# A change to a kernel

A Trainium2 kernel in Tile for eight cores. Each change is traced through the code before it is run; then its result is given, and at the end why.

## The inputs

From the reference program:

~~~python
kernel_name = 'mk_seq_preln_d1_jaxref_r4_e393f2'
~~~

The reference program's inputs, by name, type and shape, before any split over the cores:

~~~text
L0_attn_x: bfloat16 [32, 512, 256]
L0_attn_W_dq: bfloat16 [64, 256]
L0_attn_W_uq: bfloat16 [256, 64]
L0_attn_W_dkv: bfloat16 [64, 256]
L0_attn_W_uk: bfloat16 [256, 64]
L0_attn_W_uv: bfloat16 [256, 64]
L0_attn_W_o: bfloat16 [256, 256]
L0_ffn_weight: bfloat16 [256, 256]
L0_ffn_aux_weight1: bfloat16 [256, 256]
L0_ffn_aux_weight2: bfloat16 [256, 256]
L0_ffn_bias: bfloat16 [256]
~~~

## The kernel

This version passes the check below. Lines that stand in the diff are not repeated here, as marked.

~~~python
# ... lines 1 to 3 stand in the diff
AF = mybir.ActivationFunctionType
AX = mybir.AxisListType
F16, F32, BF16 = dt.float16, dt.float32, dt.bfloat16
NB, T, C, NH, HD, KVL = 4, 512, 256, 16, 16, 64
NEG = -60000.0
# ... lines 9 to 292 stand in the diff
~~~

## The check

Each version is built for the chip and then run in the instruction-level simulator with its race detector on. The run must end, and the outputs must be finite and agree with the reference within bounds. A version can fail by a data race, a semaphore race, a deadlock, NaN or inf, wrong values, a read of memory that it has not written, or a refusal by the build. The simulator fills memory that was never written with NaN and refuses most reads of bytes that still belong to an earlier tile. Tile gives a tile its slot at its first write; tiles of one tag take their slots in the order in which the code first writes them, while other ready work may be reordered; a deadlock over slots is found when the kernel is built. The race detector takes semaphore waits and drains, with what follows from them, as order. Queue order serves between TensorE's matmuls and transposes, except in the row-tile case below; on another engine it does not order a compute instruction's write after an earlier compute instruction's read, whatever the distance. It also counts as data races, when nothing orders them, two engines on one PSUM bank and 32-partition quadrant, reads included; two matmuls from different row tiles of one tiling mode into one bank and quadrant; and two Pool instructions in which different Q7 cores both read or both write the same 16 partitions, the cores being counted from each operand's start partition. A wait on an engine's compute instruction covers its earlier compute instructions. Most reads of SBUF or PSUM bytes last written under another tensor's name are refused, padding included.

## Change 1, to the kernel above

~~~diff
--- before.py
+++ after.py
@@ -1,3 +1,5 @@
+from collections import defaultdict
+from contextlib import ExitStack
 from concourse import mybir
 dt = mybir.dt
 ALU = mybir.AluOpType
@@ -9,284 +11,419 @@
 EPS = 1e-5
 def input_shard_spec():
     return {"L0_attn_x": (("core_a", "core_b", "hbm"), None, None)}
+LAG = 10
+NG = 6
+NQ = 4 * NB
 def kernel(tc, ins, outs):
+    with ExitStack() as es:
+        body(tc, ins, outs, es)
+def body(tc, ins, outs, es):
     nc = tc.nc
     out = outs[0]
     x = ins["L0_attn_x"]
-    with (
-        tc.sbuf_pool(name="cst", bufs=1) as cst,
-        tc.sbuf_pool(name="per", bufs=1) as per,
-        tc.sbuf_pool(name="wk", bufs=2) as wk,
-        tc.sbuf_pool(name="pt", bufs=3) as ptp,
-        tc.psum_pool(name="pmisc", bufs=2) as pmisc,
-        tc.psum_pool(name="psc", bufs=2) as psc,
-        tc.psum_pool(name="pst", bufs=2) as pst,
-    ):
-        xs = per.tile([128, NB, 4, C], BF16, name="xs")
-        for b in range(NB):
-            nc.sync.dma_start(out=xs[:, b], in_=x[b].rearrange("(j p) c -> p j c", p=128))
-        def load2(name, ap):
-            n, m = ap.shape
-            t = cst.tile([128, n // 128, m], BF16, name=name)
-            nc.scalar.dma_start(out=t[:], in_=ap.rearrange("(k p) m -> p k m", p=128))
-            return t
-        wdq = cst.tile([64, C], BF16, name="wdq")
-        nc.scalar.dma_start(out=wdq[:], in_=ins["L0_attn_W_dq"][:, :])
-        wuq = load2("wuq", ins["L0_attn_W_uq"])
-        wuk = load2("wuk", ins["L0_attn_W_uk"])
-        wdkv = cst.tile([64, C], BF16, name="wdkv")
-        nc.scalar.dma_start(out=wdkv[:], in_=ins["L0_attn_W_dkv"][:, :])
-        wuv = load2("wuv", ins["L0_attn_W_uv"])
-        wo = load2("wo", ins["L0_attn_W_o"])
-        w1 = load2("w1", ins["L0_ffn_weight"])
-        w2 = load2("w2", ins["L0_ffn_aux_weight1"])
-        w3 = load2("w3", ins["L0_ffn_aux_weight2"])
-        biast = cst.tile([128, C], BF16, name="biast")
-        nc.vector.memset(biast[:], 0.0)
-        nc.scalar.dma_start(out=biast[0:1, :], in_=ins["L0_ffn_bias"].rearrange("(o c) -> o c", o=1))
-        onesf = cst.tile([128, 512], F16, name="onesf")
-        nc.gpsimd.memset(onesf[:], 1.0)
-        ident = cst.tile([128, 128], F16, name="ident")
-        nc.gpsimd.affine_select(out=ident[:], in_=onesf[:, 0:128], pattern=[[1, 128]], base=0,
-                                channel_multiplier=-1, compare_op=ALU.is_equal, fill=0.0)
-        identb = cst.tile([128, 128], BF16, name="identb")
-        nc.vector.tensor_copy(out=identb[:], in_=ident[:])
-        bsel = cst.tile([128, 128], BF16, name="bsel")
-        nc.vector.memset(bsel[:], 0.0)
-        nc.vector.memset(bsel[0:1, :], 1.0)
-        zer = cst.tile([128, 512], F16, name="zer")
-        nc.vector.memset(zer[:], 0.0)
-        sel = cst.tile([128, 4, 128], F16, name="sel")
-        mskc = cst.tile([128, 4, 128], F16, name="mskc")
+    ET = mybir.EngineType
+    cst = es.enter_context(tc.sbuf_pool(name="cst", bufs=1))
+    per = es.enter_context(tc.sbuf_pool(name="per", bufs=1))
+    wk = es.enter_context(tc.sbuf_pool(name="wk", bufs=2))
+    ptp = es.enter_context(tc.sbuf_pool(name="pt", bufs=8))
+    psc = es.enter_context(tc.psum_pool(name="psc", bufs=2))
+    pst = es.enter_context(tc.psum_pool(name="pst", bufs=4))
+    es.enter_context(tc.manual_schedule(engines={ET.PE, ET.Activation, ET.DVE, ET.Pool, ET.SP}))
+    def pm(shape, dtype, name):
+        return pst.tile(shape, dtype, name=name, tag="b")
+    xs = per.tile([128, NB, 4, C], BF16, name="xs")
+    def load_x(b):
+        nc.sync.dma_start(out=xs[:, b], in_=x[b].rearrange("(j p) c -> p j c", p=128))
+    def load2(name, key):
+        ap = ins[key]
+        n, m = ap.shape
+        t = cst.tile([128, n // 128, m], BF16, name=name)
+        nc.sync.dma_start(out=t[:], in_=ap.rearrange("(k p) m -> p k m", p=128))
+        return t
+    wuq = load2("wuq", "L0_attn_W_uq")
+    wdq = cst.tile([64, C], BF16, name="wdq")
+    nc.sync.dma_start(out=wdq[:], in_=ins["L0_attn_W_dq"][:, :])
+    load_x(0)
+    wuk = load2("wuk", "L0_attn_W_uk")
+    wdkv = cst.tile([64, C], BF16, name="wdkv")
+    nc.sync.dma_start(out=wdkv[:], in_=ins["L0_attn_W_dkv"][:, :])
+    warm = cst.tile([128, 1], F32, name="warm")
+    nc.vector.memset(warm[:], 0.0)
+    nc.scalar.activation(out=warm[:], in_=warm[:], func=AF.Exp)
+    onesb = cst.tile([128, 128], BF16, name="onesb")
+    nc.vector.memset(onesb[:], 1.0)
+    onesf = cst.tile([128, 512], F16, name="onesf")
+    nc.vector.memset(onesf[:], 1.0)
+    negf = cst.tile([32, 512], F16, name="negf")
+    nc.vector.memset(negf[:], NEG)
+    zer = cst.tile([128, 32], F16, name="zer")
+    nc.vector.memset(zer[:], 0.0)
+    mhalf = cst.tile([128, 4], F32, name="mhalf")
+    nc.vector.memset(mhalf[:], -0.5)
+    bsel = cst.tile([128, 128], BF16, name="bsel")
+    nc.vector.memset(bsel[:], 0.0)
+    nc.vector.memset(bsel[0:1, :], 1.0)
+    biast = cst.tile([128, C], BF16, name="biast")
+    nc.vector.memset(biast[:], 0.0)
+    def select(out, in_, pattern, base, cm, op, fill):
+        nc.gpsimd.affine_select(out=out, in_=in_, pattern=pattern, base=base, channel_multiplier=cm,
+                                compare_op=op, fill=fill)
+    identb = cst.tile([128, 128], BF16, name="identb")
+    select(identb[:], onesb[:], [[1, 128]], 0, -1, ALU.is_equal, 0.0)
+    ident = cst.tile([128, 128], F16, name="ident")
+    select(ident[:], onesf[:, 0:128], [[1, 128]], 0, -1, ALU.is_equal, 0.0)
+    cq = cst.tile([32, 512], F16, name="cq")
+    ck = cst.tile([32, 512], F16, name="ck")
+    qPs = [per.tile([128, 4, T], F16, name=f"qP{u}") for u in range(2)]
+    kPs = [per.tile([128, 4, T], F16, name=f"kP{u}") for u in range(2)]
+    def code_rows(u):
+        for dst, src in ((qPs[u], cq), (kPs[u], ck)):
+            for r in range(4):
+                nc.sync.dma_start(out=dst[32 * r + 16:32 * r + 32],
+                                  in_=src[16:32, None, :].broadcast_to([16, 4, T]))
+    select(cq[:], onesf[0:32], [[1, 512]], 512, -32, ALU.is_ge, 0.0)
+    select(cq[:], cq[:], [[-1, 512]], -481, 32, ALU.is_ge, 0.0)
+    select(ck[:], negf[:], [[1, 512]], 480, -32, ALU.is_ge, 0.0)
+    select(ck[:], ck[:], [[0, 512]], -31, 1, ALU.not_equal, 1.0)
+    code_rows(0)
+    sel = cst.tile([128, 4, 128], F16, name="sel")
+    tri = cst.tile([128, 32], F16, name="tri")
+    triT = cst.tile([128, 32], F16, name="triT")
+    def fine_codes():
         for r in range(4):
             rs = slice(32 * r, 32 * r + 32)
-            nc.gpsimd.affine_select(out=sel[rs], in_=onesf[rs].rearrange("p (i t) -> p i t", i=4),
-                                    pattern=[[-32, 4], [1, 128]], base=0, channel_multiplier=-1,
-                                    compare_op=ALU.is_equal, fill=0.0)
-            nc.gpsimd.affine_select(out=mskc[rs], in_=zer[rs].rearrange("p (i t) -> p i t", i=4),
-                                    pattern=[[32, 4], [-1, 128]], base=0, channel_multiplier=1,
-                                    compare_op=ALU.is_ge, fill=NEG)
-        mskt = cst.tile([128, 4, 128], F16, name="mskt")
+            select(sel[rs], onesf[rs].rearrange("p (i t) -> p i t", i=4), [[-32, 4], [1, 128]], 0, -1,
+                   ALU.is_equal, 0.0)
+            select(tri[rs], zer[rs], [[-1, 32]], 0, 1, ALU.is_ge, NEG)
+    def fine_codes_t():
         for r in range(4):
             rs = slice(32 * r, 32 * r + 32)
-            nc.gpsimd.affine_select(out=mskt[rs], in_=zer[rs].rearrange("p (i t) -> p i t", i=4),
-                                    pattern=[[-32, 4], [1, 128]], base=0, channel_multiplier=-1,
-                                    compare_op=ALU.is_ge, fill=NEG)
-        onesrow = cst.tile([128, 1], F32, name="onesrow")
-        nc.vector.memset(onesrow[:], 0.0)
-        onec = cst.tile([128, 1], F32, name="onec")
-        nc.vector.memset(onec[:], 1.0)
-        for r in range(4):
-            rs = slice(32 * r, 32 * r + 32)
-            nc.gpsimd.affine_select(out=onesrow[rs], in_=onec[rs], pattern=[[1, 1]], base=16,
-                                    channel_multiplier=-1, compare_op=ALU.is_equal, fill=0.0)
-        mhalf = cst.tile([128, 4], F32, name="mhalf")
-        nc.vector.memset(mhalf[:], -0.5)
-        def pm(shape, dtype, name):
-            return pmisc.tile(shape, dtype, name=name, tag="m")
-        def transp(src, kin, name):
-            n = src.shape[2] // 128
-            t = cst.tile([128, n, kin * 128], BF16, name=name)
-            for a in range(n):
-                p = pm([128, kin, 128], BF16, "tp")
-                for k in range(kin):
-                    nc.tensor.transpose(p[:, k], src[:, k, a * 128:(a + 1) * 128], identb[:])
-                nc.vector.tensor_copy(out=t[:, a], in_=p[:].rearrange("p k m -> p (k m)"))
-            return t
-        wuqT = cst.tile([64, C], BF16, name="wuqT")
-        p = pm([64, 2, 128], BF16, "tp")
-        for k in range(2):
-            nc.tensor.transpose(p[:, k], wuq[:, k], identb[:])
-        nc.vector.tensor_copy(out=wuqT[:], in_=p[:].rearrange("p k m -> p (k m)"))
-        WQ = cst.tile([128, 2, NH, 32], F16, name="WQ")
-        WK = cst.tile([128, 2, NH, 32], F16, name="WK")
-        WV = cst.tile([128, 2, C], F16, name="WV")
-        nc.vector.memset(WQ[:], 0.0)
-        nc.vector.memset(WK[:], 0.0)
+            select(triT[rs], zer[rs], [[1, 32]], 0, -1, ALU.is_ge, NEG)
+    wuqT = cst.tile([64, C], BF16, name="wuqT")
+    WQ = cst.tile([128, 2, C], F16, name="WQ")
+    WK = cst.tile([128, 2, C], F16, name="WK")
+    WV = cst.tile([128, 2, C], F16, name="WV")
+    WF = cst.tile([128, 2, C], F16, name="WF")
+    AqT = cst.tile([128, 2, C], F16, name="AqT")
+    keffT = cst.tile([64, C], F16, name="keffT")
+    veff = cst.tile([64, C], F16, name="veff")
+    def transp2(src, dst):
+        p = pm([128, 2, 2, 128], BF16, "tp")
+        for a in range(2):
+            for k in range(2):
+                nc.tensor.transpose(p[:, a, k], src[:, k, a * 128:(a + 1) * 128], identb[:])
+        nc.scalar.copy(out=dst[:], in_=p[:].rearrange("p a k m -> p a (k m)"))
+    def two_halves(dst, lhs, rhs):
         p = pm([128, 2, C], F32, "wp")
         for k in range(2):
-            nc.tensor.matmul(p[:, k], lhsT=wdq[:, k * 128:(k + 1) * 128], rhs=wuqT[:], start=True, stop=True)
-        nc.vector.tensor_scalar(out=WQ[:, :, :, 0:16], in0=p[:].rearrange("p k (h d) -> p k h d", h=NH),
-                                scalar1=0.25, scalar2=None, op0=ALU.mult)
-        AqT = cst.tile([128, 2, C], F16, name="AqT")
-        p = pm([128, 2, C], F32, "wp")
-        for k in range(2):
-            nc.tensor.matmul(p[:, k], lhsT=wuqT[:, k * 128:(k + 1) * 128], rhs=wdq[:], start=True, stop=True)
-        nc.vector.tensor_copy(out=AqT[:], in_=p[:])
+            nc.tensor.matmul(p[:, k], lhsT=lhs[:, k * 128:(k + 1) * 128], rhs=rhs[:], start=True, stop=True)
+        return p
+    def contract(lhs, rhs):
         p = pm([64, C], F32, "wp")
         for k in range(2):
-            nc.tensor.matmul(p[:], lhsT=wuk[:, k], rhs=AqT[:, k], start=(k == 0), stop=(k == 1))
-        keffT = cst.tile([64, C], F16, name="keffT")
-        nc.vector.tensor_copy(out=keffT[:], in_=p[:])
+            nc.tensor.matmul(p[:], lhsT=lhs[:, k], rhs=rhs[:, k], start=(k == 0), stop=(k == 1))
+        return p
+    def full(lhs, rhs):
         p = pm([128, 2, C], F32, "wp")
+        for m in range(2):
+            for k in range(2):
+                nc.tensor.matmul(p[:, m], lhsT=lhs[:, k, m * 128:(m + 1) * 128], rhs=rhs[:, k],
+                                 start=(k == 0), stop=(k == 1))
+        return p
+    def ln_stats(src, j, mv, nm):
+        st = wk.tile([128, 6], F32, name="st" + nm)
+        nc.vector.bn_stats(out=st[:], in_=src[:, j])
+        nc.vector.bn_aggr(out=mv[:, j], in_=st[:])
+    def ln_rstd(mv, nm, js=slice(0, 4)):
+        rs = wk.tile([128, 4], F32, name="rs" + nm)
+        nc.gpsimd.tensor_scalar(out=rs[:, js], in0=mv[:, js, 1], scalar1=EPS, scalar2=None, op0=ALU.add)
+        nc.gpsimd.tensor_tensor(out=rs[:, js], in0=rs[:, js], in1=mhalf[:, js], op=ALU.pow)
+        return rs
+    def ln_apply(eng, xn, src, j, mv, rs):
+        eng.tensor_scalar(out=xn[:, j], in0=src[:, j], scalar1=mv[:, j, 0:1],
+                          scalar2=rs[:, j:j + 1], op0=ALU.subtract, op1=ALU.mult)
+    def ln_transpose(xn, xnT, copy):
+        pT = pm([128, 2, T], F16, "xT")
+        for j in range(4):
+            for k in range(2):
+                nc.tensor.transpose(pT[:, k, j * 128:(j + 1) * 128], xn[:, j, k * 128:(k + 1) * 128], ident[:])
+        copy(out=xnT[:], in_=pT[:])
+    state = {}
+    def a_alloc(b):
+        state[b] = dict(
+            qP=qPs[b % 2], kP=kPs[b % 2],
+            mv=wk.tile([128, 4, 2], F32, name="mv1"),
+            xn=wk.tile([128, 4, C], F16, name="xn1"),
+            xnT=wk.tile([128, 2, T], F16, name="xnT1"),
+            u={"q": wk.tile([128, 2, T], F16, name="qU"), "k": wk.tile([128, 2, T], F16, name="kU")},
+            V=wk.tile([128, 4, NH, 17], F16, name="V"),
+            x2=wk.tile([128, 4, C], F32, name="x2"),
+        )
+        nc.gpsimd.memset(state[b]["V"][:, :, :, 16:17], 1.0)
+        return state[b]
+    def a_proj(b, which, a, copy):
+        s = state[b]
+        u = s["u"][which]
+        dst = s["qP"] if which == "q" else s["kP"]
+        W = WQ if which == "q" else WK
+        p = pm([128, T], F32, "pj")
         for k in range(2):
-            nc.tensor.matmul(p[:, k], lhsT=wdkv[:, k * 128:(k + 1) * 128], rhs=keffT[:], start=True, stop=True)
-        nc.vector.tensor_copy(out=WK[:, :, :, 0:16], in_=p[:].rearrange("p k (h d) -> p k h d", h=NH))
-        woT = transp(wo, 2, "woT")
-        p = pm([64, C], F32, "wp")
-        for k in range(2):
-            nc.tensor.matmul(p[:], lhsT=wuv[:, k], rhs=woT[:, k], start=(k == 0), stop=(k == 1))
-        veff = cst.tile([64, C], F16, name="veff")
-        nc.vector.tensor_copy(out=veff[:], in_=p[:])
-        p = pm([128, 2, C], F32, "wp")
-        for k in range(2):
-            nc.tensor.matmul(p[:, k], lhsT=wdkv[:, k * 128:(k + 1) * 128], rhs=veff[:], start=True, stop=True)
-        nc.vector.tensor_copy(out=WV[:], in_=p[:])
-        def fold_ffn():
-            w1T = transp(w1, 2, "w1T")
-            W12T = cst.tile([128, 2, C], F16, name="W12T")
-            p = pm([128, 2, C], F32, "wp")
-            for m in range(2):
-                for k in range(2):
-                    nc.tensor.matmul(p[:, m], lhsT=w2[:, k, m * 128:(m + 1) * 128], rhs=w1T[:, k],
-                                     start=(k == 0), stop=(k == 1))
-            nc.vector.tensor_copy(out=W12T[:], in_=p[:])
-            WF = cst.tile([128, 2, C], F16, name="WF")
-            p = pm([128, 2, C], F32, "wp")
-            for m in range(2):
-                for k in range(2):
-                    nc.tensor.matmul(p[:, m], lhsT=W12T[:, k, m * 128:(m + 1) * 128], rhs=w3[:, k],
-                                     start=(k == 0), stop=(k == 1))
-            nc.vector.tensor_copy(out=WF[:], in_=p[:])
-            return WF
-        def layernorm(src, name):
-            st = wk.tile([128, 4, 6], F32, name="st" + name)
-            mv = wk.tile([128, 4, 2], F32, name="mv" + name)
+            nc.tensor.matmul(p[:], lhsT=W[:, k, a * 128:(a + 1) * 128], rhs=s["xnT"][:, k],
+                             start=(k == 0), stop=(k == 1))
+        copy(out=u[:, a], in_=p[:])
+        for q in range(2):
+            for r in range(4):
+                nc.sync.dma_start(out=dst[32 * r:32 * r + 16, 2 * a + q, :],
+                                  in_=u[64 * q + 16 * r:64 * q + 16 * r + 16, a, :])
+    def a_v(b, s2):
+        s = state[b]
+        p = pm([128, 2, C], F32, "pj")
+        for i in range(2):
+            st = 2 * s2 + i
+            for k in range(2):
+                nc.tensor.matmul(p[:, i], lhsT=s["xnT"][:, k, st * 128:(st + 1) * 128], rhs=WV[:, k],
+                                 start=(k == 0), stop=(k == 1))
+        nc.scalar.copy(out=s["V"][:, 2 * s2:2 * s2 + 2, :, 0:16], in_=p[:].rearrange("p s (h d) -> p s h d", h=NH))
+    def score(p, b, r, g, j):
+        qP, kP = state[b]["qP"], state[b]["kP"]
+        rs = slice(32 * r, 32 * r + 32)
+        kr = slice(32 * r, 32 * r + 31)
+        yield lambda: nc.tensor.matmul(p[:], lhsT=qP[kr, g, j * 128:(j + 1) * 128], rhs=kP[kr, g, 0:(j + 1) * 128],
+                                       start=True, stop=False, tile_position=(32 * r, 0))
+        for i in range(4):
+            c0 = j * 128 + 32 * i
+            yield lambda i=i, c0=c0: nc.tensor.matmul(p[:, c0:c0 + 32], lhsT=sel[rs, i], rhs=tri[rs],
+                                                      start=False, stop=(i == 3), tile_position=(32 * r, 0))
+    def reduce_max(out, in_):
+        nc.vector.tensor_reduce(out=out, in_=in_, axis=AX.X, op=ALU.max, negate=True)
+    def b_unit(n, k, nM):
+        b, g = divmod(n, 4)
+        p = psc.tile([128, 2, T], F32, name="sc")
+        if k < 4:
+            j, r0 = 3 - k // 2, 2 * (k % 2)
+            w = 128 * (j + 1)
+            ls = [list(score(p[:, h, 0:w], b, r0 + h, g, j)) for h in range(2)]
+            return ls, lambda: reduce_max(nM[:, r0:r0 + 2, j], p[:, :, 0:w])
+        j = 5 - k
+        w = 128 * (j + 1)
+        ls = [sum((list(score(p[:, h, i * w:(i + 1) * w], b, 2 * h + i, g, j)) for i in range(2)), [])
+              for h in range(2)]
+        return ls, lambda: reduce_max(nM[:, :, j].rearrange("p (h i) -> p h i", h=2),
+                                      p[:, :, 0:2 * w].rearrange("p h (i w) -> p h i w", i=2))
+    def b_finish(n, nM):
+        b, g = divmod(n, 4)
+        pT = pm([16, 128], F16, "mT")
+        nc.tensor.transpose(pT[:], nM[:].rearrange("p r j -> p (r j)"), ident[:])
+        mT = wk.tile([16, 128], F16, name="mTs")
+        nc.scalar.copy(out=mT[:], in_=pT[:])
+        for r in range(4):
+            nc.sync.dma_start(out=state[b]["qP"][32 * r + 31:32 * r + 32, g, :].rearrange("p (j t) -> p j t", j=4),
+                              in_=mT[4 * r:4 * r + 4, :])
+    UNITS = (((0, 0),), ((1, 0), (3, 384)), ((2, 0),))
+    def score_t(p, b, unit, r, g):
+        qP, kP = state[b]["qP"], state[b]["kP"]
+        rs = slice(32 * r, 32 * r + 32)
+        for i, off in unit:
+            w = T - i * 128
+            yield lambda i=i, off=off, w=w: nc.tensor.matmul(
+                p[:, off:off + w], lhsT=kP[rs, g, i * 128:(i + 1) * 128], rhs=qP[rs, g, i * 128:T],
+                start=True, stop=False, tile_position=(32 * r, 0))
+            for c in range(4):
+                c0 = off + 32 * c
+                yield lambda c=c, c0=c0: nc.tensor.matmul(
+                    p[:, c0:c0 + 32], lhsT=sel[rs, c], rhs=triT[rs],
+                    start=False, stop=(c == 3), tile_position=(32 * r, 0))
+    def c_unit(n, ui, r, heads):
+        b, g = divmod(n, 4)
+        unit = UNITS[ui]
+        p = pm([128, T], F32, "st")
+        tot = unit[-1][1] + T - unit[-1][0] * 128
+        e = ptp.tile([128, tot], F16, name=f"e{ui}")
+        for i, off in unit:
+            heads[r][i] = (e, off)
+        return list(score_t(p, b, unit, r, g)), lambda: nc.scalar.activation(out=e[:], in_=p[:, 0:tot], func=AF.Exp)
+    def pv(n, heads, po, rr):
+        b, g = divmod(n, 4)
+        V = state[b]["V"]
+        for r in rr:
             for j in range(4):
-                nc.vector.bn_stats(out=st[:, j], in_=src[:, j])
-                nc.vector.bn_aggr(out=mv[:, j], in_=st[:, j])
-            rs = wk.tile([128, 4], F32, name="rs" + name)
-            nm = wk.tile([128, 4], F32, name="nm" + name)
-            nc.gpsimd.tensor_scalar(out=rs[:], in0=mv[:, :, 1], scalar1=EPS, scalar2=None, op0=ALU.add)
-            nc.gpsimd.tensor_tensor(out=rs[:], in0=rs[:], in1=mhalf[:], op=ALU.pow)
-            nc.gpsimd.tensor_scalar(out=nm[:], in0=mv[:, :, 0], scalar1=-1.0, scalar2=None, op0=ALU.mult)
-            xn = wk.tile([128, 4, C], F16, name="xn" + name)
-            for j in range(4):
-                nc.gpsimd.tensor_scalar(out=xn[:, j], in0=src[:, j], scalar1=nm[:, j:j + 1],
-                                        scalar2=rs[:, j:j + 1], op0=ALU.add, op1=ALU.mult)
-            xnT = wk.tile([128, 2, T], F16, name="xnT" + name)
-            pT = pm([128, 2, T], F16, "xT")
-            for j in range(4):
-                for k in range(2):
-                    nc.tensor.transpose(pT[:, k, j * 128:(j + 1) * 128], xn[:, j, k * 128:(k + 1) * 128], ident[:])
-            nc.vector.tensor_copy(out=xnT[:], in_=pT[:])
-            return xnT
-        def stage_a(b):
-            xnT = layernorm(xs[:, b], "1")
-            qT = wk.tile([128, 4, T], F16, name="qT")
-            kT = wk.tile([128, 4, T], F16, name="kT")
-            for g in range(4):
-                p = pm([128, T], F32, "pj")
-                for k in range(2):
-                    nc.tensor.matmul(p[:], lhsT=WQ[:, k, 4 * g:4 * g + 4, :].rearrange("p h d -> p (h d)"),
-                                     rhs=xnT[:, k], start=(k == 0), stop=(k == 1))
-                nc.scalar.copy(out=qT[:, g], in_=p[:])
-                p = pm([128, T], F32, "pj")
-                for k in range(2):
-                    nc.tensor.matmul(p[:], lhsT=WK[:, k, 4 * g:4 * g + 4, :].rearrange("p h d -> p (h d)"),
-                                     rhs=xnT[:, k], start=(k == 0), stop=(k == 1))
-                nc.vector.tensor_scalar(out=kT[:, g], in0=p[:], scalar1=onesrow[:, 0:1], scalar2=None, op0=ALU.add)
-            V = wk.tile([128, 4, NH, 17], F16, name="V")
-            nc.gpsimd.memset(V[:, :, :, 16:17], 1.0)
-            for s2 in range(2):
-                p = pm([128, 2, C], F32, "pj")
-                for s in range(2):
-                    st = 2 * s2 + s
-                    for k in range(2):
-                        nc.tensor.matmul(p[:, s], lhsT=xnT[:, k, st * 128:(st + 1) * 128], rhs=WV[:, k],
-                                         start=(k == 0), stop=(k == 1))
-                nc.scalar.copy(out=V[:, 2 * s2:2 * s2 + 2, :, 0:16],
-                               in_=p[:].rearrange("p s (h d) -> p s h d", h=NH))
-            return qT, kT, V
-        def stage_b(qT, kT, g):
-            nM = wk.tile([128, 4, 4], F16, name="nM")
-            for j in range(4):
-                for r in range(4):
-                    n = (j + 1) * 128
-                    rs16 = slice(32 * r, 32 * r + 16)
-                    rs32 = slice(32 * r, 32 * r + 32)
-                    p = psc.tile([128, T], F32, name="sc")
-                    nc.tensor.matmul(p[:, 0:n], lhsT=qT[rs16, g, j * 128:(j + 1) * 128], rhs=kT[rs16, g, 0:n],
-                                     start=True, stop=False, tile_position=(32 * r, 0))
-                    for i in range(4):
-                        nc.tensor.matmul(p[:, j * 128 + 32 * i:n], lhsT=sel[rs32, i], rhs=mskc[rs32, i, 32 * i:128],
-                                         start=False, stop=(i == 3), tile_position=(32 * r, 0))
-                    nc.vector.tensor_reduce(out=nM[:, r, j:j + 1], in_=p[:, 0:n], axis=AX.X, op=ALU.max, negate=True)
-            pT = pm([16, 128], F16, "mT")
-            nc.tensor.transpose(pT[:], nM[:].rearrange("p r j -> p (r j)"), ident[:])
-            mT = wk.tile([16, 128], F16, name="mTs")
-            nc.scalar.copy(out=mT[:], in_=pT[:])
-            for r in range(4):
-                nc.sync.dma_start(out=qT[32 * r + 16:32 * r + 17, g, :].rearrange("p (j t) -> p j t", j=4),
-                                  in_=mT[4 * r:4 * r + 4, :])
-        def stage_c(qT, kT, V, g, y):
-            pts = []
-            for r2 in range(2):
-                row = []
-                for i in range(4):
-                    n = T - i * 128
-                    p = pst.tile([128, 2, T], F32, name="st")
-                    for rr in range(2):
-                        r = 2 * r2 + rr
-                        rs17 = slice(32 * r, 32 * r + 17)
-                        nc.tensor.matmul(p[:, rr, 0:n], lhsT=kT[rs17, g, i * 128:(i + 1) * 128],
-                                         rhs=qT[rs17, g, i * 128:T], start=True, stop=False,
-                                         tile_position=(32 * r, 0))
-                    for c in range(4):
-                        for rr in range(2):
-                            r = 2 * r2 + rr
-                            rs32 = slice(32 * r, 32 * r + 32)
-                            nc.tensor.matmul(p[:, rr, 0:32 * c + 32], lhsT=sel[rs32, c], rhs=mskt[rs32, c, 0:32 * c + 32],
-                                             start=False, stop=(c == 3), tile_position=(32 * r, 0))
-                    e = ptp.tile([128, 2, n], F16, name=f"e{i}")
-                    nc.scalar.activation(out=e[:], in_=p[:, :, 0:n], func=AF.Exp)
-                    row.append(e)
-                pts.append(row)
-            po = pm([128, 4, 4, 17], F32, "po")
-            for r in range(4):
-                for j in range(4):
-                    for i in range(j + 1):
-                        nc.tensor.matmul(po[:, j, r, :], lhsT=pts[r // 2][i][:, r % 2, (j - i) * 128:(j - i + 1) * 128],
-                                         rhs=V[:, i, 4 * g + r, :], start=(i == 0), stop=(i == j))
-            rec = wk.tile([128, 4, 4, 1], F32, name="rec")
-            nc.vector.reciprocal(out=rec[:], in_=po[:, :, :, 16:17])
-            nc.vector.tensor_tensor(out=y[:, :, 64 * g:64 * g + 64].rearrange("p j (h d) -> p j h d", h=4),
-                                    in0=po[:, :, :, 0:16], in1=rec[:].broadcast_to([128, 4, 4, 16]), op=ALU.mult)
-        def stage_d(b, y, WF):
-            x2 = wk.tile([128, 4, C], F32, name="x2")
-            for j in range(4):
-                nc.gpsimd.tensor_tensor(out=x2[:, j], in0=y[:, j], in1=xs[:, b, j], op=ALU.add)
-            xnT = layernorm(x2, "2")
-            ob = per.tile([128, 4, C], BF16, name=f"ob{b}")
-            th = wk.tile([128, 4, C], F16, name="th")
-            for s2 in range(2):
-                p = pm([128, 2, C], F32, "pj")
-                for s in range(2):
-                    j = 2 * s2 + s
-                    for k in range(2):
-                        nc.tensor.matmul(p[:, s], lhsT=xnT[:, k, j * 128:(j + 1) * 128], rhs=WF[:, k],
-                                         start=(k == 0), stop=False)
-                    nc.tensor.matmul(p[:, s], lhsT=bsel[:], rhs=biast[:], start=False, stop=True)
-                nc.scalar.activation(out=th[:, 2 * s2:2 * s2 + 2], in_=p[:], func=AF.Tanh)
-                for s in range(2):
-                    j = 2 * s2 + s
-                    nc.gpsimd.tensor_tensor(out=ob[:, j], in0=th[:, j], in1=x2[:, j], op=ALU.add)
-            every = per.tile([128, 8, 4 * C], BF16, name=f"every{b}")
-            with tc.collective(replica_groups=[list(range(8))], shared_outs=[every[:]], sems=1) as cc:
-                (recv,) = cc.sems
-                cc.remote_dma_broadcast_einops(every[:], ob[:].rearrange("p j c -> p (j c)"), remote_sem=recv,
-                                               repeat="R p f -> S p R f")
-                cc.wait_inc(recv, 16, acquire=[every[:]])
-            for r in range(8):
-                nc.sync.dma_start(out=out[NB * r + b].rearrange("(j p) c -> p j c", p=128),
-                                  in_=every[:, r].rearrange("p (j c) -> p j c", j=4))
-        WF = None
-        for b in range(NB):
-            qT, kT, V = stage_a(b)
-            y = wk.tile([128, 4, C], F32, name="y")
-            if b == 0:
-                WF = fold_ffn()
-            for g in range(4):
-                stage_b(qT, kT, g)
-                stage_c(qT, kT, V, g, y)
-            stage_d(b, y, WF)
+                for i in range(j + 1):
+                    e, off = heads[r][i]
+                    c0 = off + (j - i) * 128
+                    nc.tensor.matmul(po[:, j, r, :], lhsT=e[:, c0:c0 + 128], rhs=V[:, i, 4 * g + r, :],
+                                     start=(i == 0), stop=(i == j))
+    def pv_out(n, po, eng):
+        b, g = divmod(n, 4)
+        gs = slice(64 * g, 64 * g + 64)
+        rec = wk.tile([128, 4, 4, 1], F32, name="rec")
+        nc.vector.reciprocal(out=rec[:], in_=po[:, :, :, 16:17])
+        y = wk.tile([128, 4, 64], F32, name="y")
+        nc.vector.tensor_tensor(out=y[:].rearrange("p j (h d) -> p j h d", h=4),
+                                in0=po[:, :, :, 0:16], in1=rec[:].broadcast_to([128, 4, 4, 16]), op=ALU.mult)
+        eng.tensor_tensor(out=state[b]["x2"][:, :, gs], in0=y[:], in1=xs[:, b, :, gs], op=ALU.add)
+    def d_alloc(b):
+        state[b].update(
+            mv2=wk.tile([128, 4, 2], F32, name="mv2"),
+            xn2=wk.tile([128, 4, C], F16, name="xn2"),
+            xnT2=wk.tile([128, 2, T], F16, name="xnT2"),
+            th=wk.tile([128, 4, C], F16, name="th"),
+            ob=per.tile([128, 4, C], BF16, name=f"ob{b}"),
+        )
+    def d_ffn(b, s2, eng):
+        s = state[b]
+        p = pm([128, 2, C], F32, "pj")
+        for i in range(2):
+            j = 2 * s2 + i
+            for k in range(2):
+                nc.tensor.matmul(p[:, i], lhsT=s["xnT2"][:, k, j * 128:(j + 1) * 128], rhs=WF[:, k],
+                                 start=(k == 0), stop=False)
+            nc.tensor.matmul(p[:, i], lhsT=bsel[:], rhs=biast[:], start=False, stop=True)
+        sl = slice(2 * s2, 2 * s2 + 2)
+        nc.scalar.activation(out=s["th"][:, sl], in_=p[:], func=AF.Tanh)
+        eng.tensor_tensor(out=s["ob"][:, sl], in0=s["th"][:, sl], in1=s["x2"][:, sl], op=ALU.add)
+    def gather(b, js):
+        every = per.tile([128, 8, len(js) * C], BF16, name=f"every{b}_{js[0]}")
+        with tc.collective(replica_groups=[list(range(8))], shared_outs=[every[:]], sems=1) as cc:
+            (recv,) = cc.sems
+            cc.remote_dma_broadcast_einops(
+                every[:], state[b]["ob"][:, js[0]:js[-1] + 1].rearrange("p j c -> p (j c)"), remote_sem=recv,
+                repeat="R p f -> S p R f")
+            cc.wait_inc(recv, 16, acquire=[every[:]])
+        return every
+    def store(b, js, every):
+        for r in range(8):
+            nc.sync.dma_start(out=out[NB * r + b].rearrange("(j p) c -> p j c", p=128)[:, js[0]:js[-1] + 1],
+                              in_=every[:, r].rearrange("p (j c) -> p j c", j=len(js)))
+    s0 = a_alloc(0)
+    for j in range(4):
+        ln_stats(xs[:, 0], j, s0["mv"], "1")
+    rs = ln_rstd(s0["mv"], "1")
+    fine_codes()
+    for j in range(4):
+        ln_apply(nc.vector, s0["xn"], xs[:, 0], j, s0["mv"], rs)
+    p = pm([64, 2, 128], BF16, "tp")
+    for k in range(2):
+        nc.tensor.transpose(p[:, k], wuq[:, k], identb[:])
+    nc.scalar.copy(out=wuqT[:], in_=p[:].rearrange("p k m -> p (k m)"))
+    p = two_halves(AqT, wuqT, wdq)
+    nc.scalar.copy(out=AqT[:], in_=p[:])
+    p = two_halves(WQ, wdq, wuqT)
+    nc.scalar.mul(out=WQ[:], in_=p[:], mul=0.25)
+    p = contract(wuk, AqT)
+    nc.scalar.copy(out=keffT[:], in_=p[:])
+    ln_transpose(s0["xn"], s0["xnT"], nc.vector.tensor_copy)
+    p = two_halves(WK, wdkv, keffT)
+    nc.scalar.copy(out=WK[:], in_=p[:])
+    a_proj(0, "q", 0, nc.vector.tensor_copy)
+    a_proj(0, "k", 0, nc.scalar.copy)
+    a_proj(0, "q", 1, nc.vector.tensor_copy)
+    a_proj(0, "k", 1, nc.scalar.copy)
+    fine_codes_t()
+    wuv = load2("wuv", "L0_attn_W_uv")
+    wo = load2("wo", "L0_attn_W_o")
+    load_x(1)
+    w1 = load2("w1", "L0_ffn_weight")
+    w2 = load2("w2", "L0_ffn_aux_weight1")
+    w3 = load2("w3", "L0_ffn_aux_weight2")
+    nc.sync.dma_start(out=biast[0:1, :], in_=ins["L0_ffn_bias"].rearrange("(o c) -> o c", o=1))
+    code_rows(1)
+    load_x(2)
+    load_x(3)
+    fill = defaultdict(list)
+    def at(g, fn):
+        fill[g].append(fn)
+    woT = cst.tile([128, 2, C], BF16, name="woT")
+    w1T = cst.tile([128, 2, C], BF16, name="w1T")
+    W12T = cst.tile([128, 2, C], F16, name="W12T")
+    def evac(dst, mk):
+        p = mk()
+        nc.scalar.copy(out=dst[:], in_=p[:])
+    at(2, lambda: transp2(wo, woT))
+    at(3, lambda: evac(veff, lambda: contract(wuv, woT)))
+    at(4, lambda: evac(WV, lambda: two_halves(WV, wdkv, veff)))
+    at(5, lambda: a_v(0, 0))
+    at(6, lambda: a_v(0, 1))
+    at(7, lambda: transp2(w1, w1T))
+    at(8, lambda: evac(W12T, lambda: full(w2, w1T)))
+    at(9, lambda: evac(WF, lambda: full(W12T, w3)))
+    for b in range(1, NB):
+        g0 = 24 * (b - 1)
+        at(g0 + 2, lambda b=b: a_alloc(b))
+        for j in range(4):
+            at(g0 + 2 + j, lambda b=b, j=j: ln_stats(xs[:, b], j, state[b]["mv"], "1"))
+        at(g0 + 5, lambda b=b: state[b].update(rs=ln_rstd(state[b]["mv"], "1")))
+        for j in range(4):
+            at(g0 + 5, lambda b=b, j=j: ln_apply(nc.gpsimd, state[b]["xn"], xs[:, b], j, state[b]["mv"],
+                                                 state[b]["rs"]))
+        at(g0 + 9, lambda b=b: ln_transpose(state[b]["xn"], state[b]["xnT"], nc.scalar.copy))
+        for i, (which, a) in enumerate((("q", 0), ("k", 0), ("q", 1), ("k", 1))):
+            at(g0 + 11 + i + (1 if i > 1 else 0), lambda b=b, which=which, a=a: a_proj(b, which, a, nc.scalar.copy))
+        for s2 in range(2):
+            at(g0 + 18 + s2, lambda b=b, s2=s2: a_v(b, s2))
+    for b in range(NB - 1):
+        g0 = 24 * (b + 1) + LAG + 2
+        at(g0, lambda b=b: d_alloc(b))
+        for j in range(4):
+            at(g0 + 1 + j, lambda b=b, j=j: ln_stats(state[b]["x2"], j, state[b]["mv2"], "2"))
+        at(g0 + 4, lambda b=b: state[b].update(rs2=ln_rstd(state[b]["mv2"], "2")))
+        for j in range(4):
+            at(g0 + 4, lambda b=b, j=j: ln_apply(nc.gpsimd, state[b]["xn2"], state[b]["x2"], j, state[b]["mv2"],
+                                                 state[b]["rs2"]))
+        at(g0 + 8, lambda b=b: ln_transpose(state[b]["xn2"], state[b]["xnT2"], nc.scalar.copy))
+        for s2 in range(2):
+            at(g0 + 10 + s2, lambda b=b, s2=s2: d_ffn(b, s2, nc.gpsimd))
+        at(g0 + 12, lambda b=b: state[b].update(every=gather(b, range(4))))
+        at(g0 + 23 if b < NB - 2 else NG * NQ + LAG - 1, lambda b=b: store(b, range(4), state[b]["every"]))
+    nMs, heads = {}, {}
+    pos = {}
+    def pv_piece(n, half):
+        if half == 0:
+            pos[n] = pm([128, 4, 4, 17], F32, "po")
+        pv(n, heads[n], pos[n], (2 * half, 2 * half + 1))
+        if half == 1:
+            pv_out(n, pos[n], nc.gpsimd if n < NQ - 1 else nc.vector)
+    for n in range(NQ):
+        at(NG * n + NG, lambda n=n: b_finish(n, nMs[n]))
+        for half in range(2):
+            at(NG * n + LAG + NG + half, lambda n=n, half=half: pv_piece(n, half))
+    for gi in range(NG * NQ + LAG + 2):
+        lists, fins = [], []
+        if gi < NG * NQ:
+            n, k = divmod(gi, NG)
+            if k == 0:
+                nMs[n] = wk.tile([128, 4, 4], F16, name="nM")
+            ls, fin = b_unit(n, k, nMs[n])
+            lists += ls
+            fins.append(fin)
+        ci = gi - LAG
+        if 0 <= ci < NG * NQ:
+            n, k = divmod(ci, NG)
+            if k == 0:
+                heads[n] = [{} for _ in range(4)]
+            for r in ((2, 3) if k % 2 == 0 else (0, 1)):
+                l, fin = c_unit(n, k // 2, r, heads[n])
+                lists.append(l)
+                fins.append(fin)
+        while any(lists):
+            for l in lists:
+                if l:
+                    l.pop(0)()
+        for fin in fins:
+            fin()
+        for fn in fill[gi]:
+            fn()
+    b = NB - 1
+    s = state[b]
+    d_alloc(b)
+    for j in range(4):
+        ln_stats(s["x2"], j, s["mv2"], "2")
+    rs = ln_rstd(s["mv2"], "2")
+    for j in range(4):
+        ln_apply(nc.vector, s["xn2"], s["x2"], j, s["mv2"], rs)
+    ln_transpose(s["xn2"], s["xnT2"], nc.scalar.copy)
+    ev = []
+    for s2 in range(2):
+        d_ffn(b, s2, nc.vector)
+        ev.append(gather(b, range(2 * s2, 2 * s2 + 2)))
+    for s2 in range(2):
+        store(b, range(2 * s2, 2 * s2 + 2), ev[s2])
~~~

### Trace

1. Hunks in order.
 - Imports: `defaultdict` and `ExitStack` are added.
 - Constants: `LAG = 10`, `NG = 6`, `NQ = 16`.
 - Body: the whole kernel is rewritten. PSUM pools become `psc` (bufs 2) and `pst` (bufs 4, one tag "b"). `manual_schedule` is entered for five engines.
 - Mask: coarse codes in rows 16 to 31 of `qP`/`kP`, plus the fine tiles `tri` and `triT`.
 - `b_unit` packs scores two ways; `c_unit` uses one bank per head.
 - Phases are interleaved by `fill[gi]`, and the last batch gathers in two halves.

2. PSUM space. `psc.tile([128, 2, T], F32)` takes 4 KiB, two banks, and two buffers make four. The largest `pm` tiles, `[128, 2, C]` F32 and `[128, 2, T]` F16, take 2 KiB, so four buffers are four banks. Eight banks in all: it fits exactly.

3. SBUF space, roughly. `xs` 8 KiB, `qPs` and `kPs` 16, `ob` 8, `every` 3*16 + 2*8 = 64, `ptp` 8*2.5 = 20, `wk` about 43, `cst` about 20. The total is near 180 KiB, below the roughly 208 KiB usable.

4. Does the mask come out right? `cq` row p keeps ones where 512 + t - 32p >= 0 and 32p - t - 481 >= 0, which is the block t//32 = p - 16. Row 31 therefore starts as the one for block 15. `ck` row p is NEG where t >= 32p - 480, and row 31 becomes 1. For query block m = p - 16, NEG falls on keys t >= 32(m+1), the strictly later blocks. In `score`, `kr` stops before row 31, so the max uses rows 0 to 30; for block 15 no later key exists. `b_finish` then writes the negated max into row 31 of `qP`, and `score_t` uses all 32 rows with `ck` row 31 equal to 1. `sel` with `tri` masks inside the diagonal block. The arithmetic closes.

5. Who writes the `qP` and `kP` rows before the first read? `a_proj` writes rows 32r to 32r+15 by DMA for all four g, and `code_rows` writes the upper 16. For u=0 all of this stands before the main loop; `code_rows(1)` also does. Rows 31 of slot 0 are rewritten per g, and batch 2 rewrites row 31 before its own `score_t`. No unwritten read appears.

6. `c_unit` banks. Each `p` comes from `pm([128, T], F32, "st")` and receives one head r, so one row tile `(32 * r, 0)`. UNITS[1] puts w=384 at offset 0 and w=128 at offset 384. The second `start=True` clears the bank's bits after the first group has ended, so its sums are kept. On reuse, the new writer waits for the Activation engine's `Exp` reader, which waited for the earlier matmuls. This closes for row tiles too.

7. `b_unit`, k = 0 to 3. For k=0: j=3, r0=0, w=512. `score(p[:, h, 0:w], b, r0 + h, g, j)` puts head 0 in bank 0 and head 1 in bank 1. One row tile per bank; closed.

8. `b_unit`, k = 4 and 5. For n=0, k=4, gi=4: j=1 and w=256. The line `score(p[:, h, i * w:(i + 1) * w], b, 2 * h + i, g, j)` runs over i in 0, 1 with h fixed. Bank h=0 takes head 0 at `tile_position=(0, 0)` in columns 0 to 255, and head 1 at `(32, 0)` in columns 256 to 511. Bank h=1 takes heads 2 and 3 likewise. Both outputs have 128 partitions, so all four quadrants are shared. Question: does anything order the two row tiles?

9. `sum(..., [])` concatenates, so head 0's five matmuls are popped first, then head 1's five. At gi=4, `ci` = -6 gives no c lists; the queue holds h0 and h1 alternately. Between head 0's fifth matmul and head 1's first stands only head 2's fifth. No other engine reads head 0's result before `reduce_max`, which is issued after the `while any(lists)` loop. Any wait by head 1's first matmul for its `qP` or `kP` rows concerns a DMA that does not wait on these score matmuls. So only queue order remains. The Trainium skill (PSUM) states that different row tiles may not access one PSUM bank at the same time, that software must synchronize them, and that two such TensorE writes raise the collision. The check likewise withholds queue order across row tiles of one tiling mode. Tile adds only queue order between TensorE instructions. The pair is a race on any schedule that keeps these instructions.

10. k=5 repeats it with j=0, w=128, and every n from 0 to 15 does so. A middle trip, gi=28 (n=4, k=4), adds c lists on other banks, with no consumer between the two heads.

11. Slots of `V`, tag with two buffers. `a_alloc(2)` at gi=26 has `nc.gpsimd.memset(state[b]["V"]...)`, which needs the slot of V(0). The last readers of V(0) are `pv_piece(3, ...)` at 18 + 16 + half = 34 and 35. Pool also holds `ln_rstd` and `ln_apply` for batch 2 at gi=29, and TensorE transposes that `xn1` at gi=33, ahead of pv(3). If Pool and TensorE both keep strict written order, the memset waits on pv(3), pv(3) stands behind the transpose, and the transpose waits on Pool: a cycle. If the ready LN work may pass the blocked memset, the cycle opens. What `manual_schedule` enforces is not in the printed lines, so this stays possible, not certain.

12. Other rings. `e0` has four tiles per n and eight buffers; those of n are read by gi 6n+17, while n+2 starts at 6n+22. `nM` of n is consumed at 6n+6, before n+2 at 6n+12. `x2(2)` is first written at gi=65, after `d_ffn(0, 1)` at 47. These close.

13. Pool operands. `eng.tensor_tensor` in `pv_out` reads `y` and `xs` in SBUF, and PSUM is read only by the vector and scalar engines. In `fine_codes` the quadrant slices start alike for source and destination, so within one select the Q7 cores match partition for partition; between selects that start at different partitions they do not. `cq` is selected in place on partitions 0 to 31. No PSUM operand reaches Pool.

14. Gather. Each `gather` has its own `every` tile and its own `recv`, waited at 16 before the stores. The two halves of the last batch use different names. No shared semaphore is visible.

15. Ranking. The surest fault is step 9: two row tiles write one bank and quadrant with nothing but queue order between them, first at gi=4. The slot cycle of step 11 would come earlier, at build time, but depends on strict ordering that the code does not show. The forecast is a data race, with deadlock as the alternative.

Verdict before the run: it fails with a data race (chance of passing: 5 in 100).

### Result

The version deadlocked.

~~~text
concourse.bass_interp.DeadlockException: Deadlock detected!
Tile V_1346 (needed by I-1348, InstMemset from kernel.py::162) is waiting for a slot of tag 'V' (without tag= or offset=, a tile's tag is its name) of pool 'wk' (bufs=2); all of that tag's slots are held by V_182, V_383.
If the tiles on a line above must be live at the same time, raise bufs= for their tag or give some of them another tag.
Core 0, ins I-1487, InstTensorScalarPtr from kernel.py::139 deadlocked waiting for instruction I-1348, InstMemset from kernel.py::162 to start in instruction I-1487
Core 0, ins I-1488, InstTensorTensor from kernel.py::140 deadlocked waiting for instruction I-1487, InstTensorScalarPtr from kernel.py::139 to complete in instruction I-1488
Core 0, ins I-1489, InstTensorScalarPtr from kernel.py::143 deadlocked waiting for instruction I-1488, InstTensorTensor from kernel.py::140 to complete in instruction I-1489
Core 0, ins I-1490, InstTensorScalarPtr from kernel.py::143 deadlocked waiting for instruction I-1488, InstTensorTensor from kernel.py::140 to complete in instruction I-1490
Core 0, ins I-1490, InstTensorScalarPtr from kernel.py::143 deadlocked waiting for instruction I-1489, InstTensorScalarPtr from kernel.py::143 to start in instruction I-1490
Core 0, ins I-1491, InstTensorScalarPtr from kernel.py::143 deadlocked waiting for instruction I-1490, InstTensorScalarPtr from kernel.py::143 to start in instruction I-1491
Core 0, ins I-1517, InstTensorTensor from /
~~~

## Trying a fix

Step 11 found this: V_1346 is batch 2's V; V_182 and V_383 are batches 0 and 1. I-1348 is its memset; I-1487 to I-1491 are the LN work queued behind it. The cut message confirms Pool's strict order. Step 9's hidden row-tile race is mended too.

~~~diff
--- before.py
+++ after.py
@@ -160,5 +160,4 @@
             x2=wk.tile([128, 4, C], F32, name="x2"),
         )
-        nc.gpsimd.memset(state[b]["V"][:, :, :, 16:17], 1.0)
         return state[b]
     def a_proj(b, which, a, copy):
@@ -178,4 +177,6 @@
     def a_v(b, s2):
         s = state[b]
+        if s2 == 0:
+            nc.gpsimd.memset(s["V"][:, :, :, 16:17], 1.0)
         p = pm([128, 2, C], F32, "pj")
         for i in range(2):
@@ -205,10 +206,11 @@
             ls = [list(score(p[:, h, 0:w], b, r0 + h, g, j)) for h in range(2)]
             return ls, lambda: reduce_max(nM[:, r0:r0 + 2, j], p[:, :, 0:w])
-        j = 5 - k
-        w = 128 * (j + 1)
-        ls = [sum((list(score(p[:, h, i * w:(i + 1) * w], b, 2 * h + i, g, j)) for i in range(2)), [])
+        r0 = 2 * (k - 4)
+        ls = [list(score(p[:, h, 0:256], b, r0 + h, g, 1)) + list(score(p[:, h, 256:384], b, r0 + h, g, 0))
               for h in range(2)]
-        return ls, lambda: reduce_max(nM[:, :, j].rearrange("p (h i) -> p h i", h=2),
-                                      p[:, :, 0:2 * w].rearrange("p h (i w) -> p h i w", i=2))
+        def fin():
+            reduce_max(nM[:, r0:r0 + 2, 1], p[:, :, 0:256])
+            reduce_max(nM[:, r0:r0 + 2, 0], p[:, :, 256:384])
+        return ls, fin
     def b_finish(n, nM):
         b, g = divmod(n, 4)
~~~

The V memsets for batches 2 and 3 move to gi=42 and 66, after the last readers of V(0) and V(1) at 35 and 59, so each wait points backwards without more SBUF. In k=4 and 5 each bank now holds one head, with j=1 in columns 0 to 255 and j=0 in 256 to 383, hence one row tile. All sixteen maxima are still written. A further fault hidden by the build failure, perhaps around the collectives or DMAs, remains the main risk. Chance of passing: 77 in 100.

The patched version passed the check.

The run confirms that the two edits together pass the check; the patched version was not run on a chip. It cures the slot cycle. Neither hunk was tested alone, so the row-tile hunk is unproven. The change's schedule stays, but the ones column of `V` is no longer set ahead in `a_alloc`, and k=4 and 5 take two reductions each instead of one. Raising `bufs=` to 3 for the tag `V`, as the message suggests, would by the same counts open the cycle too: batch 2 would find a free slot, and batch 3's memset at gi=50 would wait for readers of V(0) at gi=34 and 35.

## Why change 1 failed

A wait for a slot must not close a cycle: nothing that the last readers of the old tile need may stand behind the waiting write in an order that its engine is held to. Here the memset of batch 2's `V` at gi=26 waits for `pv_piece(3, ...)` at gi=34 and 35. On TensorE those matmuls stand behind the transposes of batch 2's `xn1` at gi=33, these need `ln_apply` from gi=29, and on Pool that work stands behind the memset. The printed messages show the slot wait and the Pool queue; the TensorE part is read from the code, because the message is cut. The slot rule comes from the check's text: a tile takes its slot at its first write. Before the change, `stage_a(b)` came after all of the previous batch's `stage_c`, without `manual_schedule`, so two slots sufficed.

The second fault has its own rule: different row tiles of one tiling mode may not write one PSUM bank and quadrant with only queue order between them. The earlier kernel gave each `sc` tile one head.

On a chip. The build stops while the instructions are being ordered, so no program exists and nothing reaches a chip.

The trace in hindsight. Steps 11 and 15 fell short. Step 11 counted the cycle correctly but left it "possible, not certain" because "What `manual_schedule` enforces is not in the printed lines". Step 15 ranked it below the row-tile race on that ground. The printed call `tc.manual_schedule(engines={ET.PE, ET.Activation, ET.DVE, ET.Pool, ET.SP})` names both engines of the cycle, and the hand-placed `fill[gi]` order suggests that the written order is meant to be kept. The message then shows it for Pool: I-1487 waits for I-1348 to start. A build-time deadlock also precedes any race found in the simulator.

The race of steps 8 to 10 was never run by itself: the build stopped before it, and the patched version no longer has it. There `score(p[:, h, 0:256], b, r0 + h, g, 1)` and `score(p[:, h, 256:384], b, r0 + h, g, 0)` keep one head, hence one row tile, in each bank. By the rules of the check, the pairing that they replace is a data race.

To carry over. When a change fixes engine order with `manual_schedule` and allocates a batch's tiles ahead of time, compare the step of each ring's first write with the step of the last read of the tile it replaces, and follow what the engines must issue in between. A build-time slot cycle ranks ahead of a simulated race.
